# A change to a kernel

A Trainium2 kernel in raw Bass. Each change is traced through the code before it is run; then its result is given, and at the end why.

## The inputs

From the reference program:

~~~python
kernel_name = 'mk_metaformer_d1_conv_nchw256_r4_eb007f'
~~~

The reference program's inputs, by name, type and shape:

~~~text
x: float32 [2, 64, 16, 16]
L0_conv_w_qk: float32 [128, 64]
L0_conv_g_qk: float32 [128]
L0_conv_b_qk: float32 [128]
L0_conv_m_qk: float32 [128]
L0_conv_v_qk: float32 [128]
L0_conv_w_v: float32 [64, 64]
L0_conv_g_v: float32 [64]
L0_conv_b_v: float32 [64]
L0_conv_m_v: float32 [64]
L0_conv_v_v: float32 [64]
L0_conv_w_p: float32 [64, 64]
L0_conv_g_p: float32 [64]
L0_conv_b_p: float32 [64]
L0_conv_m_p: float32 [64]
L0_conv_v_p: float32 [64]
L0_ffn_Wr: float32 [64, 8]
L0_ffn_br: float32 [8]
L0_ffn_ln_g: float32 [8, 64]
L0_ffn_ln_b: float32 [8, 64]
L0_ffn_W1: float32 [8, 64, 256]
L0_ffn_b1: float32 [8, 256]
L0_ffn_W2: float32 [8, 256, 64]
L0_ffn_b2: float32 [8, 64]
~~~

## The kernel

This version passes the check below. Parts that the changes do not touch are left out, as marked.

~~~python
from contextlib import ExitStack
import numpy as np
import concourse.bass as bass
from concourse import mybir
F32 = mybir.dt.float32
F32R = mybir.dt.float32r
BF16 = mybir.dt.bfloat16
U32 = mybir.dt.uint32
ALU = mybir.AluOpType
ACT = mybir.ActivationFunctionType
AX = mybir.AxisListType
P = 128
B, C, N = 2, 64, 256
HEADS, HD = 8, 8
AREAS = 4
T = N // AREAS
HALVES = 2
NH = N // HALVES
AH = AREAS // HALVES
HP = HEADS // 2
E, HID = 8, 256
CH = E * HID // P
CE = HID // P
EP = E // 2
EPS_BN, EPS_C, EPS_T = 1e-5, 1e-6, 1e-5
CENTER = N
MEAN_B = CENTER + P
IDENT = 0
MEAN_D = IDENT + P
HMASK = MEAN_D + 1
IOTA = HMASK + HEADS
QSCALE = IOTA + E
FOLD = QSCALE + 8
BMASK = FOLD + C
NCONST = BMASK + B
GAMMA, BETA, MEAN, VAR = 0, 4, 8, 12
LNG = 16
LNB = LNG + EP
B2 = LNB + E
B1 = B2 + EP
# ... lines 41 to 47 stand in the diff
def bias_col(p, k, i):
    return (p * CE + k) * 2 + i
def metaformer(nc, x_split, x_double, consts, params, wqkv, wproj, w1, w2, out):
    ctx = ExitStack()
    with ctx:
        def sb(name, shape, dt=F32):
            return ctx.enter_context(nc.sbuf_tensor(name, shape, dt))
        def sem(name):
            return ctx.enter_context(nc.semaphore(name))
        xs = sb("xs", [P, N + P + B])
        xd = sb("xd", [P, B, N])
        cst = sb("cst", [P, NCONST])
        par = sb("par", [P, NPAR])
        wq = sb("wq", [P, 3, P])
        wp = sb("wp", [C, P])
        wpr = sb("wpr", [C, P])
        wps = sb("wps", [P, B, 2, P])
        w1s = sb("w1s", [P, EP * HID])
        w2s = sb("w2s", [P, CH, C])
        warm = sb("warm", [P, 512], BF16)
        neghalf = sb("neghalf", [P, 4])
        xc = sb("xc", [P, N])
# ... lines 70 to 82 stand in the diff
        bnv = sb("bnv", [P, 4])
        bnr = sb("bnr", [P, 4])
        bnst0 = sb("bnst0", [P, 8])
        bnms = sb("bnms", [P, 4])
        bnst = sb("bnst", [P, 8])
        ptot = sb("ptot", [P, 1])
        cpt = sb("cpt", [P, 1])
        rowmax = sb("rowmax", [P, 2, HEADS])
        sdif = sb("sdif", [P, 2, HEADS, T])
        prob = sb("prob", [P, 2, HEADS * T])
        rsum = sb("rsum", [P, AREAS, HEADS])
        rz = sb("rz", [P, AREAS, HEADS])
        rzw = sb("rzw", [P, AREAS, HEADS, P // HEADS])
        probT = sb("probT", [P, 2, HP, P])
        rzs = sb("rzs", [P, HALVES, AH * P])
        on = sb("on", [P, HALVES, AH, B, T])
        xc2 = sb("xc2", [P, HALVES, B, NH])
# ... lines 100 to 106 stand in the diff
        top = sb("top", [P, HALVES, B, 8])
        topi = sb("topi", [P, HALVES, B, 8], U32)
        dif = sb("dif", [P, HALVES, B])
        th = sb("th", [P, HALVES, B])
        g12 = sb("g12", [P, HALVES, 2, B])
        eq = sb("eq", [P, HALVES, 2, B, E])
        gate = sb("gate", [P, HALVES, B, E, C])
        gateT = sb("gateT", [P, HALVES, EP, B * NH])
# ... lines 115 to 117 left out
        yg = sb("yg", [P, HALVES, EP, B * NH])
# ... lines 119 to 121 left out
        bank = [ctx.enter_context(nc.psum_tensor(f"bank{i}", [P, 512], F32)) for i in range(8)]
        XC = [bank[7], bank[6]]
        VARB = [bank[5], bank[4]]
        RB = [bank[3], bank[2]]
        QP = [bank[0], bank[4]]
        KP = [bank[1], bank[5]]
        VP = [bank[7], bank[6]]
        S = [bank[0], bank[1]]
        BIAS = bank[5][:, 0:CH]
        PT = [bank[2], bank[3]]
# ... lines 132 to 142 stand in the diff
        stored = sem("stored")
        (p_xc, p_var, p_rb, p_q, p_k, p_v, p_pt, p_s, p_t, p_o, p_rz, p_cb, p_wps, p_xc2, p_var2,
         p_rb2, p_lg, p_gate, p_h, p_y, p_fin) = (sem("p_" + n) for n in (
            "xc", "var", "rb", "q", "k", "v", "ptot", "s", "t", "o", "rz", "cb", "wps", "xc2",
            "var2", "rb2", "lg", "gate", "h", "y", "fin"))
        (a_sq, a_ks, a_qs, a_kaff, a_q, a_v, a_wps, a_p, a_pt, a_rzs, a_sq2, a_th, a_g) = (sem("a_" + n) for n in (
            "sq", "ks", "qs", "kaff", "q", "v", "wps", "prob", "probT", "rzs", "sq2", "tanh", "gelu"))
        (v_xc, v_vare, v_xn, v_bn, v_kr, v_qr, v_kmask, v_ptot, v_max, v_sub, v_sum, v_rz, v_on, v_var2,
         v_xn2, v_lg, v_top, v_g12, v_eq, v_cb, v_yg, v_res) = (
# ... lines 152 to 160 stand in the diff
        (g_warm, g_neg, g_zero, g_rstd, g_bnr, g_kmask, g_w1g, g_rstd2) = (
            sem("g_" + n) for n in (
                "warm", "neg", "zero", "rstd", "bnr", "kmask", "w1g", "rstd2"))
        block = ctx.enter_context(nc.Block())
        @block.sync
# ... lines 166 to 175 stand in the diff
                sp.wait_ge(v_res, f + 1)
                sp.dma_start(out[:, f * NH:(f + 1) * NH], res[:, f, :]).then_inc(stored, 16)
            sp.wait_ge(stored, 16 * HALVES)
        @block.gpsimd
        def _(pool):
# ... lines 181 to 190 left out
            def norm1(f):
                pool.wait_ge(v_vare, f + 1)
                pool.tensor_tensor(rstd[:, f], vare[:, f], neghalf[:, 0:B], ALU.pow)\
                    .then_inc(g_rstd, 1)
            def w1_scaled(p):
                if p == 0:
                    pool.wait_ge(l_par, 16)
                    pool.wait_ge(l_w1, 16)
# ... lines 199 to 212 stand in the diff
                pool.wait_ge(v_yg, f * EP + i + 2)
                if i > 0:
                    pool.wait_ge(pairs_added[f], i)
                pool.tensor_tensor(acc[:, f, i, :], acc[:, f, i - 1, :] if i else yg[:, f, 0, :], yg[:, f, i + 1, :],
                                  ALU.add).then_inc(pairs_added[f], 1)
            zeros()
# ... lines 219 to 234 stand in the diff
            def exp_table():
                act.wait_ge(g_warm, 1)
                act.activation(tiny[:, :], warm[:, 0:1], ACT.Exp)
            def squares1(f):
# ... lines 239 to 242 left out
            def k_out(f):
                act.wait_ge(p_k, f + 1)
                act.wait_ge(v_bn, 5)
                act.activation(ks[:, f * NH:(f + 1) * NH], KP[f][:, 0:NH], ACT.Copy, scale=bnst[:, 1:2])\
                    .then_inc(a_ks, 1)
            def q_out(f):
                act.wait_ge(p_q, f + 1)
# ... lines 250 to 259 stand in the diff
                for b in range(B):
                    rows = slice(b * C, (b + 1) * C)
                    act.activation(qblk[rows, AH * f:AH * (f + 1), b, :],
                                   qr[rows, f * NH:(f + 1) * NH].rearrange("p (a i) -> p a i", a=AH),
                                   ACT.Identity, bias=bnst[rows, 4:5])\
                        .then_inc(a_q, 1)
            def v_blocks(f):
                act.wait_ge(p_v, f + 1)
                act.wait_ge(g_zero, 2)
                for i in range(AH):
                    for h in range(2):
                        rows, cols = slice(h * T, (h + 1) * T), slice(16 * h, 16 * h + 16)
                        a = AH * f + i
                        act.activation(vblk[rows, HP * a:HP * (a + 1), cols],
                                       VP[f][i * T:(i + 1) * T, 0:P].rearrange("p (a c) -> p a c", c=32)[:, :, cols],
                                       ACT.Copy).then_inc(a_v, 1)
            def exp(a):
                act.wait_ge(v_sub, a + 1)
                if a >= 2:
                    act.wait_ge(p_t, a - 1)
                    act.wait_ge(v_sum, a - 1)
                act.activation(prob[:, a % 2, :], sdif[:, a % 2].rearrange("p h j -> p (h j)"),
                               ACT.Exp).then_inc(a_p, 1)
            def turned(a):
                act.wait_ge(p_t, a + 1)
                if a >= 2:
                    act.wait_ge(p_o, a - 1)
                act.activation(probT[:, a % 2].rearrange("p h i -> p (h i)"), PT[a % 2][:, :],
                               ACT.Copy).then_inc(a_pt, 1)
            def inverse_sums(f):
                act.wait_ge(p_rz, f + 1)
                act.activation(rzs[:, f, :], RZ[:, f * AH * P:(f + 1) * AH * P], ACT.Copy,
                               scale=bnst[:, 2:3]).then_inc(a_rzs, 1)
            def projection_scale():
                act.wait_ge(l_wp, 16)
                act.wait_ge(v_bn, 5)
                act.activation(wpr[:, :], wp[:, :], ACT.Copy, scale=bnst[0:C, 3:4]).then_inc(wpr_ready, 1)
            def scaled_wp():
                act.wait_ge(p_wps, 1)
                for b in range(B):
                    act.activation(wps[:, b].rearrange("p k o -> p (k o)"), MISC[:, 0:2 * P], ACT.Copy,
                                   scale=cst[:, BMASK + b:BMASK + b + 1]).then_inc(a_wps, 1)
            def squares2(f):
                act.wait_ge(p_xc2, f + 1)
                act.wait_ge(v_ptot, 2)
                act.activation(sq2[:, f].rearrange("p b n -> p (b n)"), MISC[:, 0:B * NH],
                               ACT.Square, bias=cpt[:, 0:1]).then_inc(a_sq2, 1)
            def tanh(f):
                act.wait_ge(v_top, 5 * f + 5)
                act.activation(th[:, f, :], dif[:, f, :], ACT.Tanh, scale=0.5).then_inc(a_th, 1)
            def gelu(f, p):
# ... lines 311 to 313 left out
                if n >= G_RING:
                    act.wait_ge(p_y, n - G_RING + 1)
                act.wait_ge(p_h, n + 1)
                for k in range(CE):
                    for i in range(2):
                        c = bias_col(p, k, i)
                        act.activation(hg[:, n % G_RING, k, i, :], H[n % 2][i][:, k * B * NH:(k + 1) * B * NH],
                                       ACT.Gelu, bias=cb[:, c:c + 1]).then_inc(a_g, 1)
            def centred2(f):
# ... lines 323 to 332 stand in the diff
            squares1(0)
# ... lines 334 to 371 stand in the diff
            gelu(1, 3)
        @block.vector
        def _(dve):
            def bn_variance():
                dve.wait_ge(l_par, 16)
                dve.tensor_scalar(bnv[:, :], par[:, VAR:VAR + 4], EPS_BN, None, ALU.add).then_inc(v_bn, 1)
# ... lines 378 to 389 left out
            def bn_softmax_scale():
                dve.wait_ge(v_bn, 4)
                dve.wait_ge(l_cst, 16)
                dve.tensor_tensor(bnst[:, :], bnst0[:, :], cst[:, QSCALE:QSCALE + 8], ALU.mult)\
                    .then_inc(v_bn, 1)
            def centred1(f):
                dve.wait_ge(p_xc, f + 1)
                if f == 0:
                    dve.wait_ge(a_sq, 1)
                dve.tensor_copy(xc[:, f * NH:(f + 1) * NH], XC[f][:, 0:NH]).then_inc(v_xc, 1)
            def variance1(f):
# ... lines 401 to 409 stand in the diff
                dve.tensor_tensor(xn[:, f * NH:(f + 1) * NH], xc[:, f * NH:(f + 1) * NH],
                                  RB[f][:, 0:NH], ALU.mult).then_inc(v_xn, 1)
            def k_scaled(f):
                dve.wait_ge(a_ks, f + 1)
                dve.wait_ge(p_rb, f + 1)
                dve.tensor_tensor(kr[:, f * NH:(f + 1) * NH], ks[:, f * NH:(f + 1) * NH], RB[f][:, 0:NH],
                                  ALU.mult).then_inc(v_kr, 1)
            def q_scaled(f):
                dve.wait_ge(a_qs, f + 1)
                dve.wait_ge(p_rb, f + 1)
                dve.tensor_tensor(qr[:, f * NH:(f + 1) * NH], qs[:, f * NH:(f + 1) * NH], RB[f][:, 0:NH],
                                  ALU.mult).then_inc(v_qr, 1)
            def k_masked(a):
                dve.wait_ge(v_kr, a // AH + 1)
                dve.scalar_tensor_tensor(
                    out=kmask[:, a], in0=kr[:, None, a * T:(a + 1) * T].broadcast_to((P, HEADS, T)),
                    scalar=bnst[:, 5:6], in1=cst[:, HMASK:HMASK + HEADS, None].broadcast_to((P, HEADS, T)),
                    op0=ALU.add, op1=ALU.mult).then_inc(v_kmask, 1)
# ... lines 428 to 431 left out
            def score_sub(a):
                dve.wait_ge(v_max, a + 1)
                if a >= 2:
                    dve.wait_ge(a_p, a - 1)
                dve.tensor_tensor(sdif[:, a % 2], S[a % 2][:, :].rearrange("p (h j) -> p h j", h=HEADS),
                                  rowmax[:, a % 2, :, None].broadcast_to((P, HEADS, T)),
                                  ALU.subtract).then_inc(v_sub, 1)
            def prob_sum(a):
                dve.wait_ge(a_p, a + 1)
                dve.tensor_reduce(rsum[:, a, :], prob[:, a % 2, :].rearrange("p (h j) -> p h j", h=HEADS),
                                  AX.X, ALU.add).then_inc(v_sum, 1)
            def prob_inverse(f):
                areas = slice(AH * f, AH * (f + 1))
                dve.wait_ge(v_sum, AH * (f + 1))
                dve.reciprocal(rz[:, areas, :], rsum[:, areas, :]).then_inc(v_rz, 1)
            def prob_spread(f):
                areas = slice(AH * f, AH * (f + 1))
                dve.wait_ge(v_rz, f + 1)
                dve.tensor_copy(rzw[:, areas].rearrange("p a h r -> p (a h) r"),
                                rz[:, areas, :].rearrange("p a h -> p (a h)")[:, :, None]
                                .broadcast_to((P, AH * HEADS, P // HEADS))).then_inc(rzw_ready, 1)
            def normalise(f):
                dve.wait_ge(p_o, AH * (f + 1))
                dve.wait_ge(a_rzs, f + 1)
                dve.tensor_tensor(on[:, f].rearrange("p a b i -> p (a b i)"), OT[f][:, 0:AH * P],
# ... lines 457 to 470 stand in the diff
                dve.tensor_tensor(xn2[:, f, :], xc2[:, f].rearrange("p b n -> p (b n)"),
                                  MISC[:, 0:B * NH], ALU.mult).then_inc(v_xn2, 1)
# ... lines 473 to 479 stand in the diff
                dve.wait_ge(v_lg, 2 * f + 1)
                dve.tensor_tensor(lg[:, f], lgs[:, f], par[:, None, BR:BR + E].broadcast_to((P, B, E)),
                                  ALU.add).then_inc(v_lg, 1)
            def router3(f):
                dve.wait_ge(v_lg, 2 * f + 2)
                for b in range(B):
                    dve.max(top[:, f, b, :], lg[:, f, b, :]).then_inc(v_top, 1)
            def router4(f):
                dve.wait_ge(v_top, 5 * f + 2)
                for b in range(B):
                    dve.max_index(topi[:, f, b, :], top[:, f, b, :], lg[:, f, b, :]).then_inc(v_top, 1)
                dve.tensor_tensor(dif[:, f, :], top[:, f, :, 0], top[:, f, :, 1], ALU.subtract)\
                    .then_inc(v_top, 1)
            def router5(f):
                dve.wait_ge(v_top, 5 * f + 5)
                for i in range(2):
                    dve.tensor_tensor(eq[:, f, i], cst[:, None, IOTA:IOTA + E].broadcast_to((P, B, E)),
                                      topi[:, f, :, i:i + 1].broadcast_to((P, B, E)), ALU.is_equal)\
                        .then_inc(v_eq, 1)
            def gates1(f):
                dve.wait_ge(a_th, f + 1)
                dve.tensor_scalar(g12[:, f, 0, :], th[:, f, :], 0.5, 0.5, ALU.mult, ALU.add)\
                    .then_inc(v_g12, 1)
                dve.tensor_scalar(g12[:, f, 1, :], th[:, f, :], -0.5, 0.5, ALU.mult, ALU.add)\
                    .then_inc(v_g12, 1)
            def gates2(f):
                dve.wait_ge(v_g12, 2 * f + 2)
                for i in range(2):
                    dve.wait_ge(v_eq, 4 * f + 2)
# ... lines 509 to 522 stand in the diff
                                GATE[:, :]).then_inc(gate_turned[i], 1)
            def mix(f, p):
# ... lines 525 to 531 stand in the diff
            def added(f, i):
                dve.wait_ge(v_yg, f * EP + i + 2)
                if i > 0:
                    dve.wait_ge(pairs_added[f], i)
                dve.tensor_tensor(acc[:, f, i, :], acc[:, f, i - 1, :] if i else yg[:, f, 0, :], yg[:, f, i + 1, :],
                                  ALU.add).then_inc(pairs_added[f], 1)
            def result(f):
                dve.wait_ge(p_fin, 1 + 2 * f)
                dve.scalar_tensor_tensor(out=res[:, f, :], in0=FIN[f][:, 0:NH], scalar=ptot[:, 0:1],
                                         in1=xs[:, f * NH:(f + 1) * NH], op0=ALU.add, op1=ALU.add)\
                    .then_inc(v_res, 1)
            def bias_sum():
                dve.wait_ge(p_cb, 1)
                dve.tensor_tensor(cb[:, :], BIAS, par[:, B1:B1 + CH], ALU.add).then_inc(v_cb, 1)
            def projected_shift():
                dve.wait_ge(p_pt, 1)
                dve.tensor_scalar(ptot[:, :], MISC[:, 384:385], bnst[:, 7:8], None, ALU.add)\
# ... lines 549 to 623 stand in the diff
            mix(1, 1)
            added(1, 0)
            mix(1, 2)
            added(1, 1)
            mix(1, 3)
# ... lines 629 to 631 left out
        def _(pe):
            def expert_bias(c):
                if c == 0:
                    pe.wait_ge(l_w1, 16)
                    pe.wait_ge(l_par, 16)
                    pe.wait_ge(a_ks, 2)
                p = c // CE
                mm = pe.matmul(BIAS[:, 2 * c:2 * c + 2], w1s[:, c * P:(c + 1) * P],
                               par[:, LNB + 2 * p:LNB + 2 * p + 2], start=True, stop=True)
                if c == EP * CE - 1:
                    mm.then_inc(p_cb, 1)
            def fill(scratch):
                pe.matmul(scratch[:, :], warm[:, 0:P], warm[:, :], start=True, stop=True)
# ... lines 645 to 648 left out
            def fill_later():
                pe.wait_ge(v_kr, 1)
                pe.wait_ge(v_qr, 1)
                pe.wait_ge(v_xn, 1)
                fill(bank[3])
# ... lines 654 to 657 left out
            def var1_rows(f):
                pe.wait_ge(a_sq, f + 1)
                pe.matmul(VARB[f][:, 0:B], sq[:, f * NH:(f + 1) * NH], xs[:, MEAN_B:MEAN_B + B],
# ... lines 661 to 669 stand in the diff
                if f == 1:
                    pe.wait_ge(v_vare, 1)
                pe.matmul(KP[f][:, 0:NH], wq[:, 1, :], xc[:, f * NH:(f + 1) * NH], start=True, stop=True)\
                    .then_inc(p_k, 1)
            def project_q(f):
                pe.wait_ge(l_wq, 16)
                pe.wait_ge(v_xc, 2)
                if f == 1:
                    pe.wait_ge(v_vare, 2)
                pe.matmul(QP[f][:, 0:NH], wq[:, 0, :], xc[:, f * NH:(f + 1) * NH], start=True, stop=True)\
                    .then_inc(p_q, 1)
            def project_v(f):
                pe.wait_ge(l_wq, 16)
                pe.wait_ge(v_xn, f + 1)
                pe.wait_ge(v_xc, 2)
                pe.wait_ge(a_sq, 2)
                pe.matmul(VP[f][:, 0:P], xn[:, f * NH:(f + 1) * NH], wq[:, 2, :], start=True, stop=True)\
                    .then_inc(p_v, 1)
# ... lines 688 to 697 stand in the diff
            def turn(a):
                pe.wait_ge(a_p, a + 1)
                if a < 2:
                    pe.wait_ge(v_xn, 2)
                    pe.wait_ge(v_kr, 2)
# ... lines 703 to 705 left out
                for h in range(HP):
                    mm = pe.transpose(PT[a % 2][:, h * P:(h + 1) * P], prob[:, a % 2, h * P:(h + 1) * P], ident)
                mm.then_inc(p_t, 1)
            def attend(a):
                f, i = a // AH, a % AH
                pe.wait_ge(a_pt, a + 1)
                pe.wait_ge(a_v, 2 * AH * (f + 1))
# ... lines 713 to 716 left out
                for h in range(HP):
                    mm = pe.matmul(OT[f][32 * h:32 * h + 32, i * P:(i + 1) * P], vblk[:, a * HP + h, :],
                                   probT[:, a % 2, h, :], start=True, stop=True)
                mm.then_inc(p_o, 1)
            def inverse_rows(f):
                pe.wait_ge(rzw_ready, f + 1)
                if f == 0:
                    pe.wait_ge(a_v, 2 * AH * HALVES)
                else:
                    pe.wait_ge(a_rzs, 1)
                for a in range(AH * f, AH * (f + 1)):
                    mm = pe.transpose(RZ[:, a * P:(a + 1) * P], rzw[:, a].rearrange("p h r -> p (h r)"), ident)
                mm.then_inc(p_rz, 1)
            def scale_wp():
                pe.wait_ge(wpr_ready, 1)
                pe.wait_ge(l_cst, 16)
                pe.wait_ge(a_v, 2 * AH)
# ... lines 734 to 744 left out
            def centre_residual(f):
                pe.wait_ge(l_xd, 16)
                if f == 0:
                    pe.wait_ge(v_ptot, 2)
                else:
                    pe.wait_ge(v_xn2, 1)
                pe.matmul(MISC[:, 0:B * NH], xs[:, CENTER:CENTER + P],
                          xd[:, :, f * NH:(f + 1) * NH], start=True, stop=False)
            def centre_projected(f):
                pe.wait_ge(a_wps, 2)
                pe.wait_ge(v_on, f + 1)
                for b in range(B):
                    mm = pe.matmul(MISC[:, b * NH:(b + 1) * NH], wps[:, b, 0, :], on[:, f, :, b, :],
                                   start=False, stop=(b == B - 1))
# ... lines 759 to 779 stand in the diff
                pe.wait_ge(gate_spread[i], f + 1)
                if f == 0 and i == 0:
                    pe.wait_ge(a_rzs, HALVES)
                elif i == 0:
                    pe.wait_ge(gate_turned[1], f)
                else:
                    pe.wait_ge(gate_turned[0], f + 1)
                for p in range(2 * i, 2 * i + 2):
                    for b in range(B):
                        mm = pe.transpose(GATE[:, ((p % 2) * B + b) * NH:((p % 2) * B + b + 1) * NH],
                                          gate[:, f, b, 2 * p:2 * p + 2, :].rearrange("p e c -> p (e c)"), ident)
                mm.then_inc(p_gate, 1)
            def hidden(f, p):
                n = f * EP + p
                if f == 0:
# ... lines 795 to 800 stand in the diff
                    pe.wait_ge(a_pt, AREAS)
                for k in range(CE):
                    for i in range(2):
                        rows = slice(i * C, (i + 1) * C)
                        c = (p * CE + k) * P
                        mm = pe.matmul(H[n % 2][i][:, k * B * NH:(k + 1) * B * NH], w1g[rows, c:c + P],
                                       xn2[rows, f, :], start=True, stop=True)
                mm.then_inc(p_h, 1)
            def expert_out(f, p):
                n = f * EP + p
# ... lines 811 to 829 stand in the diff
            def sum_rows(f, i):
                if f == 0:
                    pe.wait_ge(pairs_added[f], EP - 1)
                    pairs = acc[:, f, EP - 2, :]
                elif i == 0:
                    pe.wait_ge(pairs_added[f], EP - 2)
                    pairs = acc[:, f, EP - 3, :]
                else:
                    pe.wait_ge(v_yg, EP * (f + 1))
                    pairs = yg[:, f, EP - 1, :]
                for b in range(B):
                    mm = pe.matmul(FIN[f][b * C:(b + 1) * C, 0:NH], cst[:, FOLD:FOLD + C],
                                   pairs[:, b * NH:(b + 1) * NH], start=False, stop=(i == 1))
                mm.then_inc(p_fin, 1)
            warm_up()
            centre1(0)
# ... lines 846 to 929 stand in the diff
    first = np.zeros((P, P + B), np.float32)
    first[:, 0:P] = np.eye(P) - same / C
    first[:, P:P + B] = (row[:, None] // C == np.arange(B)) / C
    c = np.zeros((P, NCONST), np.float32)
    c[:, IDENT:IDENT + P] = np.eye(P)
    c[:, MEAN_D] = 1.0 / P
    c[:, HMASK:HMASK + HEADS] = (row[:, None] % C) // HD == np.arange(HEADS)
    c[:, IOTA:IOTA + E] = np.arange(E).reshape(2, EP).T.reshape(E)
# ... lines 938 to 942 left out
def kernel(**inputs):
# ... lines 944 to 964 left out
    wqkv = np.zeros((B, C, 3, P), np.float32)
# ... lines 966 to 990 left out
~~~

## The check

Each version is built for the chip and then run in the instruction-level simulator with its race detector on. The run must end, and the outputs must be finite and agree with the reference within bounds. A version can fail by a data race, a semaphore race, a deadlock, NaN or inf, wrong values, a read of memory that it has not written, or a refusal by the build. The simulator fills memory that was never written with NaN and refuses most reads of bytes that still belong to an earlier tile. The race detector takes semaphore waits and drains, with what follows from them, as order. Queue order serves between TensorE's matmuls and transposes, except in the row-tile case below; on another engine it does not order a compute instruction's write after an earlier compute instruction's read, whatever the distance. It also counts as data races, when nothing orders them, two engines on one PSUM bank and 32-partition quadrant, reads included; two matmuls from different row tiles of one tiling mode into one bank and quadrant; and two Pool instructions in which different Q7 cores both read or both write the same 16 partitions, the cores being counted from each operand's start partition. A wait on an engine's compute instruction covers its earlier compute instructions. Most reads of SBUF or PSUM bytes last written under another tensor's name are refused, padding included.

## Change 1, to the kernel above

~~~diff
--- before.py
+++ after.py
@@ -41,7 +41,7 @@
 BR = B1 + CH
 WR = BR + E
 NPAR = WR + E
-G_RING = 3
+G_RING = 4
 WARM = 6
 def chunk(p, k, i):
     return (p + i * EP) * CE + k
@@ -70,13 +70,12 @@
         sq = sb("sq", [P, N])
         vare = sb("vare", [P, HALVES, B])
         rstd = sb("rstd", [P, HALVES, B])
-        rstdw = sb("rstdw", [P, HALVES, B, C])
         xn = sb("xn", [P, N])
         ks = sb("ks", [P, N])
         qs = sb("qs", [P, N])
         kr = sb("kr", [P, N])
         qr = sb("qr", [P, N])
-        kaff = sb("kaff", [P, AREAS // 2, T])
+        kaff = sb("kaff", [P, AH, T])
         kmask = sb("kmask", [P, AREAS, HEADS, T])
         qblk = sb("qblk", [P, AREAS, B, T])
         vblk = sb("vblk", [P, AREAS * HP, 32])
@@ -100,7 +99,6 @@
         sq2 = sb("sq2", [P, HALVES, B, NH])
         var2 = sb("var2", [P, HALVES, 2, B])
         rstd2 = sb("rstd2", [P, HALVES, 2, B])
-        rstdw2 = sb("rstdw2", [P, HALVES, B, P])
         xn2 = sb("xn2", [P, HALVES, B * NH])
         lgs = sb("lgs", [P, HALVES, B, E])
         lg = sb("lg", [P, HALVES, B, E])
@@ -132,11 +130,12 @@
         OT = [bank[4], bank[5]]
         RZ = bank[6]
         MISC = bank[7]
-        ROUT = [bank[4], bank[5]]
+        ROUT = [bank[4], bank[7]]
+        AT = [0, 2 * P]
         GATE = bank[6]
         H = [[bank[0], bank[1]], [bank[2], bank[3]]]
-        Y = bank[4]
-        FIN = [bank[5], bank[7]]
+        Y = [bank[4], bank[5]]
+        FIN = [bank[7], bank[6]]
         ident = cst[:, IDENT:IDENT + P]
         (l_xs, l_cst, l_par, l_wq, l_wp, l_xd, l_w1, l_w2) = (
             sem("l_" + n) for n in ("xs", "cst", "par", "wq", "wp", "xd", "w1", "w2"))
@@ -152,9 +151,7 @@
             sem("v_" + n) for n in (
                 "xc", "vare", "xn", "bn", "kr", "qr", "kmask", "ptot", "max", "sub", "sum", "rz", "on",
                 "var2", "xn2", "lg", "top", "g12", "eq", "cb", "yg", "res"))
-        (xc2_ready, wpr_ready, rstdw2_ready, rstdw_ready, rzw_ready) = (
-            sem(n) for n in (
-                "xc2_ready", "wpr_ready", "rstdw2_ready", "rstdw_ready", "rzw_ready"))
+        (xc2_ready, wpr_ready, rzw_ready) = (sem(n) for n in ("xc2_ready", "wpr_ready", "rzw_ready"))
         gate_spread = [sem(f"gate_spread{i}") for i in range(2)]
         pairs_added = [sem(f"pairs_added{f}") for f in range(HALVES)]
         gate_turned = [sem(f"gate_turned{i}") for i in range(2)]
@@ -166,10 +163,10 @@
         def _(sp):
             sp.dma_start(xs[:, :], x_split).then_inc(l_xs, 16)
             sp.dma_start(par[:, :], params).then_inc(l_par, 16)
+            sp.dma_start(wq[:, :, :], wqkv).then_inc(l_wq, 16)
             sp.dma_start(cst[:, :], consts).then_inc(l_cst, 16)
-            sp.dma_start(wq[:, :, :], wqkv).then_inc(l_wq, 16)
+            sp.dma_start(wp[:, :], wproj).then_inc(l_wp, 16)
             sp.dma_start(w1s[:, :], w1).then_inc(l_w1, 16)
-            sp.dma_start(wp[:, :], wproj).then_inc(l_wp, 16)
             sp.dma_start(xd[:, :, :], x_double).then_inc(l_xd, 16)
             sp.dma_start(w2s[:, :, :], w2).then_inc(l_w2, 16)
             for f in range(HALVES):
@@ -199,14 +196,23 @@
                 cols = slice(p * HID, (p + 1) * HID)
                 pool.tensor_scalar(w1g[:, cols], w1s[:, cols], par[:, LNG + p:LNG + p + 1], 1.0,
                                    ALU.mult, ALU.mult).then_inc(g_w1g, 1)
+            def gates_spread(f, i):
+                pool.wait_ge(v_eq, 4 * f + 4)
+                experts = slice(i * E // 2, (i + 1) * E // 2)
+                shape = (P, B, E // 2, C)
+                pool.tensor_tensor(gate[:, f, :, experts, :],
+                                   eq[:, f, 0, :, experts, None].broadcast_to(shape),
+                                   eq[:, f, 1, :, experts, None].broadcast_to(shape), ALU.add)\
+                    .then_inc(gate_spread[i], 1)
             def norm2(f, i):
                 pool.wait_ge(v_var2, 2 * f + i + 1)
                 pool.tensor_tensor(rstd2[:, f, i], var2[:, f, i],
                                    neghalf[:, 0:B], ALU.pow).then_inc(g_rstd2, 1)
             def k_masked(a):
-                pool.wait_ge(a_kaff, a // 2 + 1)
+                pool.wait_ge(l_cst, 16)
+                pool.wait_ge(a_kaff, 1)
                 pool.tensor_tensor(
-                    kmask[:, a], kaff[:, None, a // 2, :].broadcast_to((P, HEADS, T)),
+                    kmask[:, a], kaff[:, None, a - AH, :].broadcast_to((P, HEADS, T)),
                     cst[:, HMASK:HMASK + HEADS, None].broadcast_to((P, HEADS, T)), ALU.mult)\
                     .then_inc(g_kmask, 1)
             def added(f, i):
@@ -219,16 +225,22 @@
             bn_inverse()
             norm1(0)
             norm1(1)
-            k_masked(1)
             w1_scaled(0)
             w1_scaled(1)
+            k_masked(2)
             k_masked(3)
             w1_scaled(2)
             w1_scaled(3)
             norm2(0, 0)
             norm2(0, 1)
+            gates_spread(0, 0)
+            gates_spread(0, 1)
             norm2(1, 0)
             norm2(1, 1)
+            gates_spread(1, 0)
+            gates_spread(1, 1)
+            added(0, 0)
+            added(0, 1)
             added(0, 2)
         @block.scalar
         def _(act):
@@ -250,10 +262,10 @@
                 act.wait_ge(v_bn, 5)
                 act.activation(qs[:, f * NH:(f + 1) * NH], QP[f][:, 0:NH], ACT.Copy, scale=bnst[:, 0:1])\
                     .then_inc(a_qs, 1)
-            def k_shifted(a):
-                act.wait_ge(v_kr, a // AH + 1)
-                act.activation(kaff[:, a // 2, :], kr[:, a * T:(a + 1) * T], ACT.Identity, bias=bnst[:, 5:6])\
-                    .then_inc(a_kaff, 1)
+            def k_shifted():
+                act.wait_ge(v_kr, 2)
+                act.activation(kaff[:, :, :].rearrange("p a j -> p (a j)"), kr[:, NH:2 * NH], ACT.Identity,
+                               bias=bnst[:, 5:6]).then_inc(a_kaff, 1)
             def q_blocks(f):
                 act.wait_ge(v_qr, f + 1)
                 act.wait_ge(g_zero, 2)
@@ -323,10 +335,6 @@
                 act.wait_ge(p_xc2, f + 1)
                 act.activation(xc2[:, f].rearrange("p b n -> p (b n)"), MISC[:, 0:B * NH], ACT.Identity,
                                bias=cpt[:, 0:1]).then_inc(xc2_ready, 1)
-            def spread2(f):
-                act.wait_ge(g_rstd2, 2 * f + 1)
-                act.activation(rstdw2[:, f], rstd2[:, f, 0, :, None].broadcast_to((P, B, P)), ACT.Copy)\
-                    .then_inc(rstdw2_ready, 1)
             def gelu_table():
                 act.activation(tiny[:, :], warm[:, 0:1], ACT.Gelu)
             exp_table()
@@ -334,38 +342,36 @@
             squares1(1)
             k_out(0)
             q_out(0)
+            q_blocks(0)
             k_out(1)
-            k_shifted(1)
-            q_blocks(0)
+            q_out(1)
+            projection_scale()
             v_blocks(0)
-            q_out(1)
-            k_shifted(3)
-            projection_scale()
             scaled_wp()
             exp(0)
+            k_shifted()
+            q_blocks(1)
+            v_blocks(1)
             exp(1)
-            v_blocks(1)
             turned(0)
             turned(1)
-            q_blocks(1)
             inverse_sums(0)
+            exp(2)
             squares2(0)
             centred2(0)
-            exp(2)
+            turned(2)
             exp(3)
+            turned(3)
             gelu_table()
-            turned(2)
-            turned(3)
-            gelu(0, 0)
             inverse_sums(1)
             tanh(0)
+            gelu(0, 0)
+            centred2(1)
+            squares2(1)
             gelu(0, 1)
-            squares2(1)
-            centred2(1)
             gelu(0, 2)
-            spread2(1)
+            tanh(1)
             gelu(0, 3)
-            tanh(1)
             gelu(1, 0)
             gelu(1, 1)
             gelu(1, 2)
@@ -401,9 +407,6 @@
                 dve.wait_ge(p_var, f + 1)
                 dve.tensor_scalar(vare[:, f, :], VARB[f][:, 0:B], EPS_C, None, ALU.add)\
                     .then_inc(v_vare, 1)
-            def spread1(f):
-                dve.wait_ge(g_rstd, f + 1)
-                dve.tensor_copy(rstdw[:, f], rstd[:, f, :, None].broadcast_to((P, B, C))).then_inc(rstdw_ready, 1)
             def normed1(f):
                 dve.wait_ge(p_rb, f + 1)
                 dve.wait_ge(v_xc, 2)
@@ -457,14 +460,10 @@
                                   rzs[:, f, :], ALU.mult).then_inc(v_on, 1)
             def variance2(f):
                 dve.wait_ge(p_var2, f + 1)
-                dve.tensor_scalar(var2[:, f, 0, :], ROUT[f][:, 0:B], 1.0 + EPS_T, EPS_T * EPS_T,
+                dve.tensor_scalar(var2[:, f, 0, :], ROUT[f][:, AT[f]:AT[f] + B], 1.0 + EPS_T, EPS_T * EPS_T,
                                   ALU.mult, ALU.add).then_inc(v_var2, 1)
-                dve.tensor_scalar(var2[:, f, 1, :], ROUT[f][:, 0:B], EPS_T, None, ALU.add)\
+                dve.tensor_scalar(var2[:, f, 1, :], ROUT[f][:, AT[f]:AT[f] + B], EPS_T, None, ALU.add)\
                     .then_inc(v_var2, 1)
-            def spread2(f):
-                dve.wait_ge(g_rstd2, 2 * f + 1)
-                dve.tensor_copy(rstdw2[:, f], rstd2[:, f, 0, :, None].broadcast_to((P, B, P)))\
-                    .then_inc(rstdw2_ready, 1)
             def normed2(f):
                 dve.wait_ge(p_rb2, f + 1)
                 dve.wait_ge(xc2_ready, f + 1)
@@ -473,7 +472,8 @@
             def router1(f):
                 dve.wait_ge(p_lg, f + 1)
                 dve.wait_ge(g_rstd2, 2 * f + 2)
-                dve.tensor_tensor(lgs[:, f], ROUT[f][:, 64:64 + B * E].rearrange("p (b e) -> p b e", b=B),
+                dve.tensor_tensor(lgs[:, f], ROUT[f][:, AT[f] + 64:AT[f] + 64 + B * E]
+                                  .rearrange("p (b e) -> p b e", b=B),
                                   rstd2[:, f, 1, :, None].broadcast_to((P, B, E)), ALU.mult)\
                     .then_inc(v_lg, 1)
             def router2(f):
@@ -509,14 +509,6 @@
                     dve.tensor_tensor(eq[:, f, i], eq[:, f, i],
                                       g12[:, f, i, :, None].broadcast_to((P, B, E)), ALU.mult)\
                         .then_inc(v_eq, 1)
-            def gates_spread(f, i):
-                dve.wait_ge(v_eq, 4 * f + 4)
-                experts = slice(i * E // 2, (i + 1) * E // 2)
-                shape = (P, B, E // 2, C)
-                dve.tensor_tensor(gate[:, f, :, experts, :],
-                                  eq[:, f, 0, :, experts, None].broadcast_to(shape),
-                                  eq[:, f, 1, :, experts, None].broadcast_to(shape), ALU.add)\
-                    .then_inc(gate_spread[i], 1)
             def gates_turned(f, i):
                 dve.wait_ge(p_gate, 2 * f + i + 1)
                 dve.tensor_copy(gateT[:, f, 2 * i:2 * i + 2, :].rearrange("p e n -> p (e n)"),
@@ -525,7 +517,7 @@
                 n = f * EP + p
                 dve.wait_ge(p_y, n + 1)
                 dve.wait_ge(gate_turned[p // 2], f + 1)
-                dve.scalar_tensor_tensor(out=yg[:, f, p, :], in0=Y[:, 0:B * NH],
+                dve.scalar_tensor_tensor(out=yg[:, f, p, :], in0=Y[n % 2][:, 0:B * NH],
                                          scalar=par[:, B2 + p:B2 + p + 1],
                                          in1=gateT[:, f, p, :], op0=ALU.add, op1=ALU.mult)\
                     .then_inc(v_yg, 1)
@@ -549,75 +541,66 @@
                     .then_inc(v_ptot, 1)
                 dve.tensor_copy(cpt[:, :], MISC[:, 386:387]).then_inc(v_ptot, 1)
             bn_variance()
+            centred1(1)
             bn_scale()
+            variance1(0)
             bn_mean()
-            centred1(1)
-            variance1(0)
+            centred1(0)
             bn_shift()
-            centred1(0)
             bn_softmax_scale()
             variance1(1)
-            spread1(0)
+            q_scaled(0)
             k_scaled(0)
-            q_scaled(0)
             k_masked(0)
-            spread1(1)
+            k_masked(1)
             normed1(0)
-            k_scaled(1)
-            q_scaled(1)
-            normed1(1)
             score_max(0)
             score_sub(0)
             score_max(1)
             score_sub(1)
+            k_scaled(1)
+            q_scaled(1)
+            normed1(1)
             projected_shift()
             prob_sum(0)
             prob_sum(1)
             prob_inverse(0)
             prob_spread(0)
-            k_masked(2)
-            normalise(0)
             score_max(2)
             score_sub(2)
+            normalise(0)
             score_max(3)
+            score_sub(3)
             variance2(0)
-            score_sub(3)
-            spread2(0)
+            bias_sum()
             prob_sum(2)
             router1(0)
             normed2(0)
-            router2(0)
-            router3(0)
-            bias_sum()
-            router4(0)
             prob_sum(3)
             prob_inverse(1)
             prob_spread(1)
+            router2(0)
+            router3(0)
+            router4(0)
+            router5(0)
             gates1(0)
-            router5(0)
             gates2(0)
-            gates_spread(0, 0)
             normalise(1)
-            gates_spread(0, 1)
-            gates_turned(0, 0)
             variance2(1)
-            gates_turned(0, 1)
-            mix(0, 0)
             router1(1)
             normed2(1)
             router2(1)
             router3(1)
             router4(1)
-            mix(0, 1)
             router5(1)
+            gates_turned(0, 0)
+            mix(0, 0)
             gates1(1)
             gates2(1)
-            added(0, 0)
-            gates_spread(1, 0)
-            gates_spread(1, 1)
+            gates_turned(0, 1)
+            mix(0, 1)
             mix(0, 2)
             gates_turned(1, 0)
-            added(0, 1)
             mix(0, 3)
             gates_turned(1, 1)
             mix(1, 0)
@@ -661,9 +644,11 @@
                           start=True, stop=True).then_inc(p_var, 1)
             def spread1(f):
                 pe.wait_ge(l_cst, 16)
-                pe.wait_ge(rstdw_ready, f + 1)
-                pe.transpose(RB[f][:, 0:NH], rstdw[:, f].rearrange("p b c -> p (b c)"), ident)\
-                    .then_inc(p_rb, 1)
+                pe.wait_ge(g_rstd, f + 1)
+                for b in range(B):
+                    mm = pe.matmul(RB[f][b * C:(b + 1) * C, 0:NH], rstd[:, f, b:b + 1].broadcast_to((P, C)),
+                                   ident, start=True, stop=True)
+                mm.then_inc(p_rb, 1)
             def project_k(f):
                 pe.wait_ge(l_wq, 16)
                 pe.wait_ge(v_xc, 2)
@@ -688,10 +673,11 @@
             def scores(a):
                 if a < 2:
                     pe.wait_ge(a_q, B)
-                if a >= 2:
+                    pe.wait_ge(v_kmask, a + 1)
+                else:
                     pe.wait_ge(a_q, 2 * B)
                     pe.wait_ge(v_sub, a - 1)
-                pe.wait_ge(g_kmask if a % 2 else v_kmask, a // 2 + 1)
+                    pe.wait_ge(g_kmask, a - 1)
                 pe.matmul(S[a % 2][:, :], qblk[:, a].rearrange("p b i -> p (b i)"),
                           kmask[:, a].rearrange("p h j -> p (h j)"), start=True, stop=True)\
                     .then_inc(p_s, 1)
@@ -759,21 +745,26 @@
                 mm.then_inc(p_xc2, 1)
             def var2_rows(f):
                 pe.wait_ge(a_sq2, f + 1)
-                for b in range(B):
-                    mm = pe.matmul(ROUT[f][:, b:b + 1], sq2[:, f, b, :], cst[:, MEAN_D:MEAN_D + 1],
+                if f == 1:
+                    pe.wait_ge(xc2_ready, 2)
+                for b in range(B):
+                    mm = pe.matmul(ROUT[f][:, AT[f] + b:AT[f] + b + 1], sq2[:, f, b, :], cst[:, MEAN_D:MEAN_D + 1],
                                    start=True, stop=True)
                 mm.then_inc(p_var2, 1)
             def spread2(f):
-                pe.wait_ge(rstdw2_ready, f + 1)
+                pe.wait_ge(g_rstd2, 2 * f + 1)
                 pe.wait_ge(xc2_ready, f + 1)
-                for b in range(B):
-                    mm = pe.transpose(MISC[:, b * NH:(b + 1) * NH], rstdw2[:, f, b, :], ident)
+                if f == 1:
+                    pe.wait_ge(v_lg, 3)
+                for b in range(B):
+                    mm = pe.transpose(MISC[:, b * NH:(b + 1) * NH],
+                                      rstd2[:, f, 0, b:b + 1].broadcast_to((P, P)), ident)
                 mm.then_inc(p_rb2, 1)
             def logits(f):
                 pe.wait_ge(xc2_ready, f + 1)
                 pe.wait_ge(v_var2, 2 * f + 2)
                 for b in range(B):
-                    mm = pe.matmul(ROUT[f][:, 64 + b * E:64 + (b + 1) * E], xc2[:, f, b, :],
+                    mm = pe.matmul(ROUT[f][:, AT[f] + 64 + b * E:AT[f] + 64 + (b + 1) * E], xc2[:, f, b, :],
                                    par[:, WR:WR + E], start=True, stop=True)
                 mm.then_inc(p_lg, 1)
             def gate_rows(f, i):
@@ -795,6 +786,8 @@
                     pe.wait_ge(g_w1g, p + 1)
                 if p == 0:
                     pe.wait_ge(v_xn2, f + 1)
+                if n == 0:
+                    pe.wait_ge(v_sub, AREAS)
                 if n >= 2:
                     pe.wait_ge(a_g, 2 * CE * (n - 1))
                 if n == 1:
@@ -811,19 +804,21 @@
                 if n == 0:
                     pe.wait_ge(l_w2, 16)
                     pe.wait_ge(v_lg, 1)
+                elif n == 1:
+                    pe.wait_ge(v_on, 2)
                 else:
-                    pe.wait_ge(v_yg, n)
+                    pe.wait_ge(v_yg, n - 1)
                 for k in range(CE):
                     pe.wait_ge(a_g, 2 * CE * n + 2 * (k + 1))
                     for i in range(2):
-                        mm = pe.matmul(Y[i * C:(i + 1) * C, 0:B * NH], w2s[:, chunk(p, k, i), :],
+                        mm = pe.matmul(Y[n % 2][i * C:(i + 1) * C, 0:B * NH], w2s[:, chunk(p, k, i), :],
                                        hg[:, n % G_RING, k, i, :], start=(k == 0), stop=(k == CE - 1))
                 mm.then_inc(p_y, 1)
             def projected_rows(f):
                 if f == 0:
-                    pe.wait_ge(v_lg, 3)
+                    pe.wait_ge(v_xn2, 2)
                 else:
-                    pe.wait_ge(v_xn2, 2)
+                    pe.wait_ge(gate_turned[1], 2)
                 for b in range(B):
                     pe.matmul(FIN[f][b * C:(b + 1) * C, 0:NH], wps[:, b, 1, 0:C], on[:, f, :, b, :],
                               start=True, stop=False)
@@ -846,84 +841,76 @@
             centre1(1)
             fill(bank[2])
             var1_rows(0)
-            fill(bank[2])
             var1_rows(1)
             project_k(0)
             project_q(0)
             spread1(0)
             project_k(1)
+            project_q(1)
             fill(bank[2])
             fill(bank[2])
             fill(bank[2])
-            project_v(0)
-            project_q(1)
-            fill_later()
             spread1(1)
             scores(0)
             scores(1)
+            project_v(0)
+            project_v(1)
             scale_wp()
-            for c in range(0, 2):
-                expert_bias(c)
             fill_later()
-            project_v(1)
-            for c in range(2, 3):
+            for c in range(0, 3):
                 expert_bias(c)
             shift_of_v()
+            turn(0)
+            scores(2)
             for c in range(3, 5):
                 expert_bias(c)
-            fill_later()
-            turn(0)
+            scores(3)
+            centre_residual(0)
             turn(1)
+            attend(0)
             for c in range(5, EP * CE):
                 expert_bias(c)
-            attend(0)
             attend(1)
             inverse_rows(0)
-            centre_residual(0)
-            scores(2)
             centre_projected(0)
-            scores(3)
+            turn(2)
             var2_rows(0)
             logits(0)
             spread2(0)
-            turn(2)
             turn(3)
-            centre_residual(1)
             hidden(0, 0)
             attend(2)
             attend(3)
             inverse_rows(1)
+            centre_residual(1)
             hidden(0, 1)
+            centre_projected(1)
             expert_out(0, 0)
-            centre_projected(1)
-            gate_rows(0, 0)
+            var2_rows(1)
             hidden(0, 2)
-            var2_rows(1)
-            gate_rows(0, 1)
             logits(1)
             spread2(1)
             expert_out(0, 1)
+            gate_rows(0, 0)
+            gate_rows(0, 1)
             hidden(0, 3)
             expert_out(0, 2)
             hidden(1, 0)
+            expert_out(0, 3)
             gate_rows(1, 0)
-            expert_out(0, 3)
+            gate_rows(1, 1)
             hidden(1, 1)
-            gate_rows(1, 1)
-            projected_rows(0)
             expert_out(1, 0)
             hidden(1, 2)
             expert_out(1, 1)
+            projected_rows(0)
+            sum_rows(0, 1)
+            projected_rows(1)
             hidden(1, 3)
-            projected_rows(1)
             expert_out(1, 2)
-            sum_rows(0, 1)
             expert_out(1, 3)
             sum_rows(1, 0)
             sum_rows(1, 1)
-            fill_later()
-            fill_later()
-            fill_later()
 def shape_constants():
     row = np.arange(P)
     same = row[:, None] // C == row[None, :] // C
~~~

### Trace

1. The diff, in order.
 - `G_RING` goes from 3 to 4 (ring `hg`). `rstdw`, `rstdw2` and their semaphores go; `kaff` is `[P, AH, T]`.
 - `ROUT` is banks 4, 7 with `AT = [0, 256]`; `Y` is banks 4, 5; `FIN` is banks 7, 6.
 - DMAs of `wq`, `wp`, `w1` are reordered.
 - Pool gains `gates_spread`, `k_masked(2)`, `added(0,0)` and `added(0,1)`; it loses `k_masked(1)`.
 - ACT: one `k_shifted()`; `spread2` goes; new order.
 - DVE: `spread1`, `spread2`, `gates_spread` go; it takes `k_masked(1)`; `mix` reads `Y[n % 2]`; new order.
 - PE: `spread1` and `spread2` read broadcast columns; waits change in `spread1`, `scores`, `var2_rows`, `spread2`, `hidden`, `expert_out`, `projected_rows`; new order.

2. Space. The ring grows by one slot, CE*2*B*NH = 1024 elements if fp32, 4 KiB; 1 KiB and 2 KiB are freed. Growth is small. DMA order changes nothing in correctness: each load has its own semaphore.

3. `spread1`: does it give the same values? `lhsT = rstd[:, f, b:b+1].broadcast_to((P, C))` times `ident` gives out[m, n] = rstd[n], on partitions 64b to 64b+63. K is 128, so there is one row tile; the outputs are column tiles 0 and 64. `rstd` is written by Pool `norm1`, and `pe.wait_ge(g_rstd, f + 1)` covers it. In `spread2`, the transpose of a `(P, P)` step-0 view gives rstd2[n] in every row, and `g_rstd2 >= 2f+1` is 1 or 3; Pool order is (0,0), (0,1), (1,0), (1,1), so 3 is `norm2(1,0)`. SBUF sources and PSUM outputs are legal for TensorE.

4. Opening phase, banks. VARB is 5, 4. `project_k(1)` writes bank 5 after `v_vare >= 1`, and `project_q(1)` bank 4 after `v_vare >= 2`. Is `v_vare` 2 reachable? DVE reaches `variance1(1)` with only p_var, the bn chain, `centred1(1)`, `centred1(0)` and loads before it; none needs `project_q(1)`. The `v_bn` order (variance, scale, mean, shift, softmax) is unchanged, and `centred1(1)` remains the first `v_xc`. The body of `squares1` is left out.

5. `scores(0)` overwrites bank 0 (QP[0]) and `scores(1)` bank 1 (KP[0]). `a_q >= 2` comes from `q_blocks(0)`, after `k_out(0)` and `q_out(0)` on ACT. `v_kmask` reaches 1, then 2, from DVE `k_masked(0)`, `(1)`, both needing `v_kr >= 1`. Does DVE see `bnst` there? `k_scaled(0)` waited `a_ks >= 1`, and `k_out` waited `v_bn >= 5`, so it is ordered.

6. Areas 2 and 3: `k_shifted` waits `v_kr >= 2`, and 128 columns go into `kaff` viewed as 2*64. Pool indexes `a - AH` = 0, 1, after `a_kaff >= 1`. `scores(2)` waits `g_kmask >= 1` and `scores(3)` waits 2, matching. The bank reuse waits `v_sub >= 1` and 2. `score_max(2)` rewrites `rowmax` slot 0: it needs p_s from `scores(2)`, which waited `v_sub >= 1`, so the old read is ordered.

7. Possible cycle: ACT `v_blocks(0)` needs `project_v(0)`, which stands behind `scores(1)`. Those need only `q_blocks(0)` and DVE masks, both earlier. ACT `scaled_wp` needs PE past `project_v(1)`, which needs `v_xn >= 2`. DVE before that needs `p_s` 2, `a_ks` 2, `a_qs` 2; ACT has issued `k_out(1)`, `q_out(1)` before. No cycle.
 `fill_later` writes bank 3 after all three RB[0] readers. `turn(0)` and `turn(1)` write banks 2 and 3 after `v_xn >= 2`; DVE runs `q_scaled(1)` before `normed1(1)`, so it is covered.

8. `centre_residual(0)` now comes early into bank 7. It waits `v_ptot >= 2`. The ACT read by `scaled_wp` precedes `exp(0)`, and `turn(0)` earlier on PE waited `a_p >= 1`. Its open group lasts until `centre_projected(0)`; between them PE writes banks 3, 4, 5, 6 only, so no start flag clears it. The same holds for half 1, with `hidden(0,1)` on banks 2, 3 between. The body of `shift_of_v` is left out, but its place after `scale_wp` is kept.

9. Middle chain: `turn(1)` needs `exp(1)`, behind `v_blocks(1)`, which has p_v 2. `inverse_rows(0)` needs `rzw_ready` 1 and `a_v` 8. `normalise(0)` follows `score_sub(2)`, whose p_s 3 and a_p 1 are ready. `turn(2)` needs a_p 3: `exp(2)` follows `inverse_sums(0)` and wants v_sub 3, p_t 1, v_sum 1. `turned(2)` before `exp(3)` needs p_t 3 and p_o 1, both earlier. All reachable.

10. `BIAS` (bank 5) against `attend(2)`: part of `attend` is left out. PE ran `hidden(0,0)` first with `v_xn2 >= 1`, and DVE `bias_sum` precedes `normed2(0)`. Closed by that wait. `hidden(0,0)` on banks 0, 1 waits `v_sub >= 4`; `hidden(0,1)` on 2, 3 waits `a_pt >= 4`.

11. Bank 7 as both MISC and ROUT[1]. `var2_rows(1)` writes columns 256, 257 after `a_sq2 >= 2` and `xc2_ready >= 2`, so both ACT readers are done. `logits(1)` writes 320 to 335 after `v_var2 >= 4`. Does `spread2(1)` collide with the DVE read in `router1(1)`? It waits `v_lg >= 3`. The DVE order gives router1(0)=1, router2(0)=2, router1(1)=3. `router1(1)` needs `g_rstd2` 4; Pool gets there after `gates_spread(0,*)`, which needs `v_eq` 4, and `gates2(0)` precedes `variance2(1)`. No cycle, and `normed2(1)` follows `router1(1)`.

12. Y ring. n=0: bank 4 after `v_lg >= 1`, the last ROUT[0] read. n=1: bank 5 after `v_on >= 2`, the last OT[1] read. n=2 waits `v_yg >= 1` (mix 0); n=7 waits 6 (mix 5). H slots wait `a_g >= 4(n-1)`: n=2 waits 4, n=7 waits 24. `hg` slot 0 is rewritten at n=4 after `p_y >= 1`, and slot 3 at n=7 after 4. All match.

13. Gates. `v_eq` is 4 and 8 for the two Pool spreads; all operands start at partition 0, so each Q7 core keeps its own partitions, and none lies in PSUM. `gate_rows(0,0)` waits `a_rzs >= 2`, `(0,1)` `gate_turned[0] >= 1`, `(1,0)` `gate_turned[1] >= 1`, `(1,1)` `gate_turned[0] >= 2`. DVE `gates1(1)` waits for `tanh(1)` behind `gelu(0,2)`, whose p_h 3 comes from `hidden(0,2)`, ahead of `gate_rows` on PE. `expert_out(0,3)` waits `v_yg >= 2`, and `mix(0,1)` needs only p_y 2 and p_gate 2, earlier on PE.

14. Tail. Pool `added(0,i)` waits v_yg 2, 3, 4 and the previous pair count, so acc reads are ordered; `pairs_added[0]` ends at 3. FIN[0], bank 7, is written after `v_xn2 >= 2`, the last MISC reader. FIN[1], bank 6, is written after `gate_turned[1] >= 2`, the last GATE reader. Its open group sees only banks 2 to 5 before `sum_rows(1,*)`. p_fin runs 1, 2, 3, and `result` waits 1 and 3. DVE keeps `added(1,0)`, `(1,1)`, matching the `EP - 2` wait.

15. Weighing: no fault was found. The riskiest new access is `spread2(1)` writing bank 7 beside ROUT[1], closed by `pe.wait_ge(v_lg, 3)`; after it, the step-0 stationary operands. The left-out bodies keep their relative places. The forecast is a pass.

Verdict before the run: it passes the check (chance of passing: 88 in 100).

### Result

The version passed the check.

## Why change 1 passed

A near version deadlocked:

~~~text
DeadlockException: Deadlock detected!
simulate(): machine quiescent with 23 timeline(s) still parked — deadlock:
  core 0 I-202: parked on SemWait { wait: SyncWait { sync_type: semaphore, id: 122, ant_name: Some("p_xc2"), wait_mode: sem_ge_imm, wait_value: Some(2), wait_reg: None }, receive_overhead_ns: 8 }
  core 0 I-357: parked on SemWait { wait: SyncWait { sync_type: semaphore, id: 141, ant_name: Some("a_tanh"), wait_mode: sem_ge_imm, wait_value: Some(1), wait_reg: None }, receive_overhead_ns: 7 }
[cut]
~~~

From that version to this one:

~~~diff
--- before.py
+++ after.py
@@ -365,8 +365,8 @@
             gelu_table()
             inverse_sums(1)
+            tanh(0)
             gelu(0, 0)
             centred2(1)
             squares2(1)
-            tanh(0)
             gelu(0, 1)
             gelu(0, 2)
~~~

The riskiest place is the Scalar queue around `tanh(0)`. In the passing version the order is `inverse_sums(1)`, `tanh(0)`, `gelu(0, 0)`, `centred2(1)`. `tanh(0)` waits for `v_top` 5, which `router4(0)` completes before Vector reaches `gates1(0)`. That step waits `act`'s `a_th` 1, gets it, and Vector goes on to `normalise(1)`. This brings `v_on` to 2, on which `centre_projected(1)` waits before it raises `p_xc2` to 2.

The near version put `tanh(0)` after `centred2(1)` and `squares2(1)`. `centred2(1)` runs `act.wait_ge(p_xc2, f + 1)`, value 2. That needs `centre_projected(1)`, hence `pe.wait_ge(v_on, f + 1)`, hence `normalise(1)`. On Vector that stands behind `gates1(0)` with `dve.wait_ge(a_th, f + 1)`, and `tanh(0)` stands behind `centred2(1)`. The cycle closes.

The message names both ends: I-202 parked on `p_xc2` 2 and I-357 on `a_tanh` 1, the semaphore held in `a_th`. The deciding rule comes from the code: each engine meets its waits in its program's order. The Trainium skill's hang page calls this an unsatisfiable set of waits. The same cycle would likely hang a chip (not run).

The trace in hindsight. The forecast was right, but no step closed the place that mattered. Step 9 stops at `exp(3)`. Step 11 says "`gates2(0)` precedes `variance2(1)`. No cycle" without asking what feeds `gates1(0)`, namely `tanh(0)`. Step 13 follows only `tanh(1)`. The conclusions hold because `tanh(0)` is ahead of `centred2(1)`.

Step 13 is false in "`mix(0,1)` needs only p_y 2 and p_gate 2": its own waits are `p_y` 2 and `gate_turned[0]` 1, while `p_gate` 2 belongs to `gates_turned(0, 1)` ahead of it. The other counts recompute correctly.

Steps 4, 8 and 10 lean partly on left-out bodies (`squares1`, `shift_of_v`, `attend`). The pass settles those doubts for the simulator.

To carry over. When a change reorders the calls of several engines' queues, take each cross-engine wait, here `a_th` in `gates1(0)`, and check that its producer is not queued behind a wait that the blocked engine must itself release through later calls.
